# A change to a kernel

A Trainium2 kernel in raw Bass. Each change is traced through the code before it is run; then its result is given, and at the end why.

## The inputs

From the reference program:

~~~python
kernel_name = 'mk_seq_postln_d2_jaxref_r8_98fd07'
~~~

The reference program's inputs, by name, type and shape:

~~~text
L0_attn_hidden_states: float32 [1, 1024, 512]
L0_attn_w_q_down: float32 [512, 192]
L0_attn_w_q_up_nope: float32 [192, 4096]
L0_attn_w_q_up_rope: float32 [192, 2048]
L0_attn_w_kv_down: float32 [512, 64]
L0_attn_w_k_rope: float32 [512, 64]
L0_attn_w_uk: float32 [4096, 64]
L0_attn_w_uv: float32 [4096, 64]
L0_attn_w_out: float32 [4096, 512]
L0_ffn_W: float32 [512, 512]
L0_ffn_b: float32 [512]
L0_ffn_A: float32 [64, 512]
L0_ffn_B: float32 [512, 64]
L0_ffn_gate_w: float32 [4, 512]
L0_ffn_gate_b: float32 [4]
L1_attn_w_qkv: float32 [1536, 512]
L1_attn_q_ln_w: float32 [512]
L1_attn_q_ln_b: float32 [512]
L1_attn_k_ln_w: float32 [512]
L1_attn_k_ln_b: float32 [512]
L1_attn_w_out: float32 [512, 512]
L1_ffn_ln_w: float32 [512]
L1_ffn_gate_w: float32 [1792, 512]
L1_ffn_up_w: float32 [1792, 512]
L1_ffn_down_w: float32 [512, 1792]
~~~

## The kernel

This version passes the check below. Parts that the changes do not touch are left out, as marked.

~~~python
from contextlib import ExitStack
import numpy as np
import concourse.bass as bass
from concourse import mybir
F32 = mybir.dt.float32
F32R = mybir.dt.float32r
BF16 = mybir.dt.bfloat16
ACT = mybir.ActivationFunctionType
ALU = mybir.AluOpType
AX = mybir.AxisListType
P = 128
S = 1024
D = 512
ST = S // P
DK = D // P
BANK = 512
NEG = -3.0e38
H0, QL, KVL, DN, DR, DV = 32, 192, 64, 128, 64, 128
PAIRS = H0 // 2
SCALE0 = float(1.0 / np.sqrt(np.float32(DN + DR)))
SWAPS = ((slice(64, 96), slice(96, 128)), (slice(96, 128), slice(64, 96)))
# ... lines 22 to 38 left out
def from_one(eng, sem, value):
    if not (isinstance(value, int) and value <= 0):
# ... lines 41 to 67 left out
def stage_latent(nc, io, keep):
    with ExitStack() as ctx:
# ... lines 70 to 79 left out
        pj = [al.ps(f"pj{i}", [P, BANK]) for i in range(3)]
# ... lines 81 to 88 left out
        with nc.Block() as block:
# ... lines 90 to 118 left out
            def _(pe):
# ... lines 120 to 128 left out
                for n in range(2):
                    pe.wait_ge(xTl_ok, 4 * n + 4)
                    half = slice(n * BANK, (n + 1) * BANK)
# ... lines 132 to 145 left out
            def _(act):
# ... lines 147 to 149 left out
                for n in range(2):
                    half = slice(n * BANK, (n + 1) * BANK)
# ... lines 152 to 164 left out
            def _(dve):
# ... lines 166 to 173 left out
                rope = slice(64, 128)
                for n in range(2):
                    half = slice(n * BANK, (n + 1) * BANK)
                    dve.wait_ge(proj_ps, 3 * n + 1)
                    dve.tensor_tensor(k_f[rope, half], pj[0][rope, :], keep.cos[rope, half], ALU.mult).then_inc(dve_ev, 1)
                    for to, at in SWAPS:
                        dve.scalar_tensor_tensor(out=k_sw[to, half], in0=pj[0][at, :], scalar=-1.0, in1=keep.sin[at, half],
                                                 op0=ALU.mult, op1=ALU.mult).then_inc(dve_ev, 1)
                    dve.wait_ge(dve_ev, 5 * n + 3)
                    dve.tensor_tensor(k_f[rope, half], k_f[rope, half], k_sw[rope, half], ALU.add).then_inc(kf_ok, 1)
# ... lines 184 to 192 left out
def stage_mla(nc, io, keep):
    with ExitStack() as ctx:
# ... lines 195 to 201 left out
        q_f = [al.sb(f"q_f{e}", [P, S]) for e in range(2)]
        q_sw = [al.sb(f"q_sw{e}", [P, S]) for e in range(2)]
        q_h = [al.sb(f"q_h{e}", [P, S], F32R) for e in range(2)]
        q_l = [al.sb(f"q_l{e}", [P, S], F32R) for e in range(2)]
        probs = [al.sb(f"probs{i}", [P, S]) for i in range(4)]
        stat = al.sb("stat", [P, 3, 4])
        pt = [al.sb(f"pt{g}", [P, 2, 4 * (g + 1), BANK]) for g in range(2)]
# ... lines 209 to 212 left out
        mb = [al.ps(f"mb{i}", [P, BANK]) for i in range(2)]
        names = ("scores negmax exp recip pnorm pt_ps pt_ev pv olat_h wt_ps wlat_ps wlat_ev "
                 "wsplit qp qlat qadd qh ql wo_ps wo_h op").split()
        (scores, negmax, exped, recip, pnorm, pt_ps, pt_ev, pv, olat_h, wt_ps, wlat_ps, wlat_ev,
         wsplit, qp, qlat, qadd, qh_ok, ql_ok, wo_ps, woh_ok, op) = (al.sem("b_" + n) for n in names)
        mb_read = [al.sem(f"b_mb_read{i}") for i in range(2)]
        NS = 2 * ST
        groups = []
        for n in range(NS):
# ... lines 222 to 225 left out
        QUERIES = [(0, 0), (0, 1), (1, 0), (1, 1)]
        WORK = {1: [("out", 0)], 2: [("out", 1), ("up", 0)], 3: [("values", 1)], 4: [("out", 2), ("out", 3)],
                5: [("latent", 0), ("out", 4)], 6: [("out", 5), ("out", 6)], 7: [("out", 7)], 8: [("out_weights", 0)],
                9: [("query", 0)], 10: [("query", 1)], 11: [("query", 2)],
                12: [("query", 3)], 15: [("values", 0)]}
# ... lines 231 to 233 left out
        def pair_of(kind, k):
            if kind in ("up", "latent", "query"):
                return 1
            return -1 if kind == "out" or (kind, k) == ("values", 1) else 0
        def works(rnd, n=None):
            kept = (1,) if rnd == -1 else (0, 1) if rnd == 0 else (-1, 0) if rnd == PAIRS - 1 else (-1,) if rnd == PAIRS else (-1, 0, 1)
            return [w for m in range(NS) for w in WORK.get(m, ()) if pair_of(*w) in kept and n in (None, m)]
        def reads(rnd, kind, k):
            same = lambda r: [w for w in works(r) if bank(*w) == bank(kind, k)]
            if not isinstance(rnd, int):
                return rnd * len(same(1)) + (reads(1, kind, k) - len(same(1)))
            return sum(len(same(r)) for r in range(-1, rnd)) + same(rnd).index((kind, k)) + 1
        def shape_of(rnd):
            return rnd if isinstance(rnd, int) else 1
        with nc.Block() as block:
            @block.sync
            def _(sp):
                def pair(p, more):
                    if more:
                        sp.wait_ge(wt_ps, p + 1)
                        sp.wait_ge(wlat_ps, p + 1)
                        sp.wait_ge(wsplit, 4 * p + 4)
# ... lines 256 to 259 left out
                with sp.Fori(1, PAIRS - 1) as p:
                    pair(p, True)
            @block.tensor
            def _(pe):
                def bank_free(rnd, kind, k):
                    from_one(pe, mb_read[bank(kind, k)], reads(rnd, kind, k) - 1)
# ... lines 266 to 280 left out
                def query(rnd, r, k):
                    t, h = QUERIES[k]
                    if k == 0:
                        pe.wait_ge(wsplit, 4 * r + 4)
                    bank_free(rnd, "query", k)
                    cols, half = slice(t * P, (t + 1) * P), slice(h * BANK, (h + 1) * BANK)
                    three(pe, mb[k % 2][:], [
                        (wa_h[:, cols], keep.cqa_h[:, half]), (wa_h[:, cols], keep.cqa_l[:, half]),
                        (wa_l[:, cols], keep.cqa_h[:, half]), (wb_hl[:, cols], keep.cqb_hh[:, half]),
                        (wb_hl[0:64, cols], keep.cqb_l[0:64, half])]).then_inc(qp, 1)
                def score(p, n):
                    i, e = n // 2, n % 2
                    from_one(pe, exped, NS * p + n - 1)
# ... lines 294 to 296 left out
                    rows = slice(i * P, (i + 1) * P)
                    width = (i + 1) * P
                    for c0 in range(0, width, BANK):
                        w = min(BANK, width - c0)
                        keys = slice(c0, c0 + w)
# ... lines 302 to 309 left out
                def turn(p, n):
                    pe.wait_ge(pnorm, NS * p + n + 1)
                    for g, (m, j0, nb) in enumerate(groups):
                        if m == n:
                            from_one(pe, pt_ev, NG * p + g - 1)
                            for b in range(nb):
                                last = pe.transpose(tb[g % 2][:, b, :], probs[n % 4][:, (j0 + b) * P:(j0 + b + 1) * P],
                                                    keep.ident[:])
                            last.then_inc(pt_ps, 1)
                def values(rnd, p, g):
                    pe.wait_ge(pt_ev, NG * p + (8 if g == 0 else NG))
                    bank_free(rnd, "values", g)
                    for j in range(4 * (g + 1)):
                        off = max(0, j - 4 * g) * P
                        for e in range(2):
                            last = pe.matmul(mb[g][64 * e:64 * e + 64, off:BANK], keep.ckv[:, j, :],
                                             pt[g][:, e, j, off:BANK], start=(j == 0), stop=(j == 4 * g + 3))
# ... lines 327 to 333 left out
                def out(rnd, p, j):
                    if j in (0, 4):
                        pe.wait_ge(mb_read[j // 4], reads(rnd - 1 if j == 0 else rnd, "values", j // 4))
                    if j == 0:
                        pe.wait_ge(mb_read[1], reads(rnd - 1, "out_weights", 0))
                    bank_free(rnd, "out", j)
                    rows = slice(j * P, (j + 1) * P)
                    three(pe, mb[OUT_BANK[j]][:], [(ol_h[:, rows], wo_h[:]), (ol_h[:, rows], wo_l[:]),
                                             (ol_l[:, rows], wo_h[:])]).then_inc(op, 1)
                work = {"up": up, "latent": latent, "query": query, "values": values, "out_weights": out_weights, "out": out}
                def steps(rnd):
                    for n in range(NS):
                        score(rnd, n)
                        if n >= 2:
                            turn(rnd, n - 2)
                        elif not (isinstance(rnd, int) and rnd == 0):
                            turn(rnd - 1, NS - 2 + n)
                        for kind, k in works(shape_of(rnd), n):
                            work[kind](rnd, rnd + pair_of(kind, k), k)
                for kind, k in works(-1):
                    work[kind](-1, 0, k)
                steps(0)
                with pe.Fori(1, PAIRS - 1) as rnd:
                    steps(rnd)
                steps(PAIRS - 1)
                turn(PAIRS - 1, NS - 2)
                turn(PAIRS - 1, NS - 1)
                for kind, k in works(PAIRS):
                    work[kind](PAIRS, PAIRS - 1, k)
            @block.scalar
            def _(act):
                def up(rnd, r, k):
                    act.wait_ge(wt_ps, r + 1)
                    act.copy(nope_t[:].rearrange("p e c -> p (e c)"), mb[0][:, 0:2 * QL]).then_inc(mb_read[0], 1)
                def latent(rnd, r, k):
                    act.wait_ge(wlat_ps, r + 1)
                    for w, m, c, ok in ((wa_f, P, 0, wlat_ev), (wb_f, 64, P, mb_read[0])):
# ... lines 371 to 373 left out
                    act.wait_ge(mb_read[0], reads(rnd, "latent", 0))
                    act.wait_ge(wq_in, (r + 1) * (16 * NWQ))
                    from_one(act, qp, 4 * r)
                    act.copy(wa_h[:], wa_f[:]).then_inc(wsplit, 1)
                    act.copy(wb_hl[0:64, :], wb_f[:]).then_inc(wsplit, 1)
                def query(rnd, r, k):
                    e, half = QUERIES[k]
                    act.wait_ge(qp, 4 * r + k + 1)
                    act.mul(q_f[e][0:64, half * BANK:(half + 1) * BANK], mb[k % 2][0:64, :], SCALE0).then_inc(qlat, 1)
                def values(rnd, p, g):
                    act.wait_ge(pv, 2 * p + g + 1)
                    from_one(act, op, 8 * p)
                    act.copy(ol_h[:, g * BANK:(g + 1) * BANK], mb[g][:]).then_inc(olat_h, 1)
                def out_weights(rnd, p, k):
                    act.wait_ge(wo_ps, p + 1)
                    act.copy(wo_h[:], mb[1][:]).then_inc(woh_ok, 1)
                def split_query(r, e):
                    act.wait_ge(qlat, 4 * r + 2 * e + 2)
                    act.wait_ge(qadd, 4 * r + 2 * e + 2)
                    act.copy(q_h[e][:], q_f[e][:]).then_inc(qh_ok, 1)
                def exp(p, n):
                    act.wait_ge(negmax, NS * p + n + 1)
                    w, s = (n // 2 + 1) * P, n % 4
                    act.activation(probs[s][:, 0:w], sc[n % 2][:, 0:w], ACT.Exp, bias=stat[:, 0, s:s + 1],
                                   accum_out=stat[:, 1, s:s + 1]).then_inc(exped, 1)
                def turned(p, n):
                    i, e = n // 2, n % 2
                    for g, (m, j0, nb) in enumerate(groups):
                        if m == n:
                            act.wait_ge(pt_ps, NG * p + g + 1)
                            act.copy(pt[i // 4][:, e, j0:j0 + nb, (i % 4) * P:(i % 4 + 1) * P],
                                     tb[g % 2][:, 0:nb, :]).then_inc(pt_ev, 1)
                work = {"up": up, "latent": latent, "query": query, "values": values, "out_weights": out_weights}
                def steps(rnd):
                    more = not (isinstance(rnd, int) and rnd == PAIRS - 1)
                    for n in range(NS):
                        if n >= NS - 2 and more:
                            act.wait_ge(scores, NS * rnd + n + 1)
                            split_query(rnd + 1, n % 2)
                        if n >= 2:
                            turned(rnd, n - 2)
                        elif not (isinstance(rnd, int) and rnd == 0):
                            turned(rnd - 1, NS - 2 + n)
                        exp(rnd, n)
                        for kind, k in works(shape_of(rnd), n):
                            if kind in work:
                                work[kind](rnd, rnd + pair_of(kind, k), k)
                for kind, k in works(-1):
                    work[kind](-1, 0, k)
                for e in range(2):
                    split_query(0, e)
                steps(0)
                with act.Fori(1, PAIRS - 1) as rnd:
                    steps(rnd)
                steps(PAIRS - 1)
                turned(PAIRS - 1, NS - 2)
                turned(PAIRS - 1, NS - 1)
                for kind, k in works(PAIRS):
                    if kind in work:
                        work[kind](PAIRS, PAIRS - 1, k)
            @block.vector
            def _(dve):
                def query(rnd, r, k):
                    e, h = QUERIES[k]
                    rope, half = slice(64, 128), slice(h * BANK, (h + 1) * BANK)
                    dve.wait_ge(qp, 4 * r + k + 1)
                    for to, at in SWAPS:
                        dve.scalar_tensor_tensor(out=q_sw[e][to, half], in0=mb[k % 2][at, :], scalar=-SCALE0,
                                                 in1=keep.sin[at, half], op0=ALU.mult, op1=ALU.mult)
                    dve.wait_ge(qlat, 4 * r + k + 1)
                    last = dve.scalar_tensor_tensor(out=q_f[e][rope, half], in0=mb[k % 2][rope, :], scalar=SCALE0,
                                                    in1=keep.cos[rope, half], op0=ALU.mult, op1=ALU.mult)
                    last.then_inc(mb_read[k % 2], 1)
                def values(rnd, p, g):
                    dve.wait_ge(olat_h, 2 * p + g + 1)
                    half = slice(g * BANK, (g + 1) * BANK)
                    dve.tensor_tensor(ol_l[:, half], mb[g][:], ol_h[:, half].bitcast(F32), ALU.subtract).then_inc(mb_read[g], 1)
                def out_weights(rnd, p, k):
                    dve.wait_ge(woh_ok, p + 1)
                    dve.tensor_tensor(wo_l[:], mb[1][:], wo_h[:].bitcast(F32), ALU.subtract).then_inc(mb_read[1], 1)
                def out(rnd, p, j):
                    dve.wait_ge(op, 8 * p + j + 1)
                    dve.tensor_tensor(keep.x[:, j, :], mb[OUT_BANK[j]][:], keep.x[:, j, :],
                                      ALU.add).then_inc(mb_read[OUT_BANK[j]], 1)
                def split_query(r, e):
                    dve.wait_ge(qh_ok, 2 * r + e + 1)
                    dve.tensor_tensor(q_l[e][:], q_f[e][:], q_h[e][:].bitcast(F32), ALU.subtract).then_inc(ql_ok, 1)
                def row_max(p, n):
                    dve.wait_ge(scores, NS * p + n + 1)
# ... lines 463 to 474 stand in the diff
                    for n in range(NS):
                        if n == NS - 1 and more:
                            split_query(rnd + 1, 0)
                        row_max(rnd, n)
                        if n >= 1:
                            normalise(rnd, n - 1)
                        if n == NS - 1:
                            if more:
                                split_query(rnd + 1, 1)
                            normalise(rnd, n)
                        for kind, k in works(shape_of(rnd), n):
                            if kind in work:
                                work[kind](rnd, rnd + pair_of(kind, k), k)
                for kind, k in works(-1):
                    if kind in work:
                        work[kind](-1, 0, k)
                for e in range(2):
                    split_query(0, e)
                steps(0)
                with dve.Fori(1, PAIRS - 1) as rnd:
                    steps(rnd)
                steps(PAIRS - 1)
                for kind, k in works(PAIRS):
                    if kind in work:
                        work[kind](PAIRS, PAIRS - 1, k)
            @block.gpsimd
            def _(pool):
                def lower_weights(r):
                    pool.wait_ge(wsplit, 4 * r + 2)
                    pool.tensor_tensor(wa_l[:], wa_f[:], wa_h[:].bitcast(F32), ALU.subtract).then_inc(wsplit, 1)
# ... lines 505 to 524 stand in the diff
        self.st, self.mv = al.sb(name + "_st", [P, n, 6]), al.sb(name + "_mv", [P, n, 2])
        self.sd, self.rs = al.sb(name + "_sd", [P, n]), al.sb(name + "_rs", [P, n])
        self.st_ok, self.mv_ok, self.ve_ok, self.sd_ok, self.rs_ok, self.x_ok = (
            al.sem(f"{name}_{s}") for s in ("st", "mv", "ve", "sd", "rs", "x"))
    def stats(self, dve, t, x):
        dve.bn_stats(self.st[:, t, :], x).then_inc(self.st_ok, 1)
        dve.wait_ge(self.st_ok, t + 1)
        dve.bn_aggr(self.mv[:, t, :], self.st[:, t, :]).then_inc(self.mv_ok, 1)
    def variance(self, dve, eps=1e-5):
        dve.wait_ge(self.mv_ok, self.n)
        dve.tensor_scalar(self.sd[:], self.mv[:, :, 1], eps, None, ALU.add).then_inc(self.ve_ok, 1)
    def root(self, act):
        act.wait_ge(self.ve_ok, 1)
        act.activation(self.sd[:], self.sd[:], ACT.Sqrt).then_inc(self.sd_ok, 1)
    def inverse(self, dve):
        dve.wait_ge(self.sd_ok, 1)
        dve.reciprocal(self.rs[:], self.sd[:]).then_inc(self.rs_ok, 1)
        dve.wait_ge(self.rs_ok, 1)
    def apply(self, dve, t, x):
        dve.tensor_scalar(x, x, self.mv[:, t, 0:1], self.rs[:, t:t + 1], ALU.subtract, ALU.mult).then_inc(self.x_ok, 1)
RANKS = (8, 16, 32, 64)
MR = RANKS[-1]
NR = len(RANKS)
CLIP = 8.0
HD1 = 16
SCALE1 = HD1 ** -0.5
def stage_route(nc, io, keep):
    with ExitStack() as ctx:
        al = Alloc(nc, ctx)
        w_f, ag_f, b_f = al.sb("c_w", [P, DK, D]), al.sb("c_ag", [MR + NR, D]), al.sb("c_b", [P, DK, MR])
        bias, gate_b = al.sb("c_bias", [P, D]), al.sb("c_gate_b", [P, NR])
        wT_h, wT_l = al.sb("wT_h", [P, DK, D], F32R), al.sb("wT_l", [P, DK, D], F32R)
        agT_h, agT_l = al.sb("agT_h", [P, DK, MR + NR], F32R), al.sb("agT_l", [P, DK, MR + NR], F32R)
        bT_h, bT_l = al.sb("bT_h", [MR, DK, P], F32R), al.sb("bT_l", [MR, DK, P], F32R)
        xT_h, xT_l = al.sb("x1T_h", [P, DK, S], F32R), al.sb("x1T_l", [P, DK, S], F32R)
        ag = al.sb("ag", [P, ST, MR + NR])
        ag_t = al.sb("ag_t", [MR + NR, S])
        top, less, gate = al.sb("top", [P, ST]), al.sb("less", [P, ST, NR]), al.sb("gate", [P, ST, NR])
        loT_h, loT_l = al.sb("loT_h", [MR, ST, P], F32R), al.sb("loT_l", [MR, ST, P], F32R)
        tr = [al.ps(f"c_tr{i}", [P, DK, P]) for i in range(2)]
        pag = [al.ps(f"c_ag{i}", [P, 4, MR + NR]) for i in range(2)]
        po = [al.ps(f"c_po{i}", [P, D]) for i in range(4)]
        n1, n2 = Norm(al, "n1", ST), Norm(al, "n2", ST)
        names = "w_in b_in tr_ps tr_h tr_l ag_ps ag_ev route biased out_ps out_ev"
        w_in, b_in, tr_ps, tr_h, tr_l, ag_ps, ag_ev, route, biased, out_ps, out_ev = (
            al.sem("c_" + n) for n in names.split())
        jobs = [([w_f[:, t, k * P:(k + 1) * P] for k in range(DK)], (wT_h, wT_l), slice(t * P, (t + 1) * P)) for t in range(DK)]
        jobs += [([ag_f[:, k * P:(k + 1) * P] for k in range(DK)], (agT_h, agT_l), slice(0, MR + NR))]
        jobs += [([b_f[:, t, :] for t in range(DK)], (bT_h, bT_l), slice(0, P))]
        JX = len(jobs)
        jobs += [([keep.x[:, j, k * P:(k + 1) * P] for k in range(DK)], (xT_h, xT_l), slice(j * P, (j + 1) * P)) for j in range(ST)]
        JL = len(jobs)
        jobs += [([ag[:, 4 * n + t, 0:MR] for t in range(4)], (loT_h[:, 4 * n:4 * n + 4], loT_l[:, 4 * n:4 * n + 4]),
                  slice(0, P)) for n in range(2)]
        def shape(n):
            src, dst, cols = jobs[n]
            return src[0].shape[0], src[0].shape[1]
        with nc.Block() as block:
            @block.sync
            def _(sp):
                sp.dma_start(w_f[:], io["L0_ffn_W"].rearrange("(t p) n -> p t n", p=P)).then_inc(w_in, 16)
                sp.dma_start(ag_f[0:MR, :], io["L0_ffn_A"]).then_inc(w_in, 16)
                sp.dma_start(ag_f[MR:MR + NR, :], io["L0_ffn_gate_w"]).then_inc(w_in, 16)
                sp.dma_start(b_f[:], io["L0_ffn_B"].rearrange("(t p) n -> p t n", p=P)).then_inc(w_in, 16)
                sp.dma_start(bias[:], io["L0_ffn_b"].partition_broadcast(P)).then_inc(b_in, 16)
                sp.dma_start(gate_b[:], io["L0_ffn_gate_b"].partition_broadcast(P)).then_inc(b_in, 16)
                sp.dma_start(keep.wqkv, io["L1_attn_w_qkv"].rearrange("(t p) n -> p t n", p=P)).then_inc(keep.wqkv_in, 16)
                for n, name in enumerate(("q_ln_w", "q_ln_b", "k_ln_w", "k_ln_b")):
                    sp.dma_start(keep.qk_ln[:, n, :], io["L1_attn_" + name].partition_broadcast(P)).then_inc(keep.ln_in, 16)
            @block.tensor
            def _(pe):
                def turn(n):
                    rows, cols = shape(n)
                    if n >= 2:
                        pe.wait_ge(tr_l, n - 1)
                    for b, src in enumerate(jobs[n][0]):
                        last = pe.transpose(tr[n % 2][0:cols, b, 0:rows], src, keep.ident[0:rows, 0:rows])
                    last.then_inc(tr_ps, 1)
                pe.wait_ge(w_in, 64)
                for n in range(JX):
# ... lines 605 to 608 left out
                for n in range(2):
                    pe.wait_ge(tr_l, JX + 4 * n + 4)
                    half = slice(n * BANK, (n + 1) * BANK)
# ... lines 612 to 622 left out
                def ffn(j, start):
                    cols = slice(j * P, (j + 1) * P)
# ... lines 625 to 648 left out
            def _(act):
# ... lines 650 to 659 left out
                for n in range(2):
                    act.wait_ge(ag_ps, n + 1)
                    act.copy(ag_t[:, n * BANK:(n + 1) * BANK], po[n][0:MR + NR, :]).then_inc(ag_ev, 1)
# ... lines 663 to 669 left out
            def _(dve):
# ... lines 671 to 690 left out
                for j in range(ST):
                    last = dve.tensor_tensor(ag[:, j, MR:MR + NR], ag[:, j, MR:MR + NR], gate_b[:], ALU.add)
# ... lines 693 to 696 left out
                dve.tensor_tensor(less[:], scores, top[:].unsqueeze(2).to_broadcast([P, ST, NR]), ALU.is_lt).then_inc(route, 1)
                dve.wait_ge(route, 3)
                for r in range(1, NR - 1):
                    dve.tensor_tensor(less[:, :, r], less[:, :, r], less[:, :, r - 1], ALU.mult).then_inc(route, 1)
                    dve.wait_ge(route, 3 + r)
                for r in range(1, NR):
                    c0, c1 = RANKS[r - 1], RANKS[r]
                    dve.tensor_tensor(ag[:, :, c0:c1], ag[:, :, c0:c1],
                                      less[:, :, r - 1:r].to_broadcast([P, ST, c1 - c0]), ALU.mult).then_inc(route, 1)
                for n in range(JL, JL + 2):
                    split(n)
                for j in range(ST):
                    dve.wait_ge(out_ps, j + 1)
                    dve.wait_ge(biased, j + 1)
                    dve.tensor_tensor(keep.x[:, j, :], po[j % 4][:], keep.x[:, j, :], ALU.add).then_inc(out_ev, 1)
# ... lines 712 to 718 left out
            def _(pool):
                pool.wait_ge(b_in, 32)
                for j in range(ST):
                    pool.wait_ge(tr_ps, JX + j + 1)
                    pool.tensor_tensor(keep.x[:, j, :], keep.x[:, j, :], bias[:], ALU.add).then_inc(biased, 1)
def stage_qkv(nc, io, keep):
    with ExitStack() as ctx:
# ... lines 726 to 735 left out
        jobs = [([keep.x[:, j, k * P:(k + 1) * P] for k in range(DK)], xT_h, xT_l, slice(j * P, (j + 1) * P)) for j in range(ST)]
        jobs += [([keep.wqkv[:, t, k * P:(k + 1) * P] for k in range(DK)], wT_h, wT_l, slice(t * P, (t + 1) * P)) for t in range(NW)]
        order = [(j, c) for c in range(2) for j in range(ST)] + [(j, 2) for j in range(ST)]
        dest = (keep.q, keep.k, keep.v)
        with nc.Block() as block:
# ... lines 741 to 745 left out
            def _(pe):
# ... lines 747 to 753 left out
                for n, (j, c) in enumerate(order):
# ... lines 755 to 758 left out
                    rows, cols = slice(j * P, (j + 1) * P), slice(c * D, (c + 1) * D)
# ... lines 760 to 771 left out
            def _(dve):
# ... lines 773 to 775 left out
                for n, (j, c) in enumerate(order):
# ... lines 777 to 783 left out
                    if c == 2:
# ... lines 785 to 790 left out
                        dve.scalar_tensor_tensor(out=keep.q[:, j, :], in0=keep.q[:, j, :], scalar=SCALE1,
                                                 in1=keep.qk_ln[:, 0, :], op0=ALU.mult, op1=ALU.mult).then_inc(scaled_q, 1)
                        dve.wait_ge(scaled_q, j + 1)
                        dve.scalar_tensor_tensor(out=keep.q[:, j, :], in0=keep.qk_ln[:, 1, :], scalar=SCALE1,
                                                 in1=keep.q[:, j, :], op0=ALU.mult, op1=ALU.add).then_inc(done, 1)
            @block.gpsimd
            def _(pool):
                pool.wait_ge(keep.ln_in, 64)
                for j in range(ST):
                    pool.wait_ge(nq.x_ok, 2 * j + 1)
                    pool.tensor_tensor(keep.k[:, j, :], keep.k[:, j, :], keep.qk_ln[:, 2, :], ALU.mult).then_inc(scaled_k, 1)
                    pool.wait_ge(scaled_k, j + 1)
                    pool.tensor_tensor(keep.k[:, j, :], keep.k[:, j, :], keep.qk_ln[:, 3, :], ALU.add).then_inc(done, 1)
H1 = 32
HG = 4
# ... lines 806 to 825 left out
def chunk_cols(c):
    j, half = CHUNKS[c]
    first = max(j * P, half * BANK)
    return first, (half + 1) * BANK - first
# ... lines 830 to 843 left out
def stage_alibi(nc, io, keep):
    with ExitStack() as ctx:
# ... lines 846 to 850 left out
        RING = 3
        probs = [al.sb(f"l1_probs{i}", [P, HG, BANK]) for i in range(RING)]
# ... lines 853 to 859 left out
        banks = al.ps("l1_banks", [P, SLOTS + 1, BANK])
        pv = banks[:, SLOTS, :]
        turn_k, turn_q = (banks[:, 2 * n:2 * n + 2, :].rearrange("p b c -> p (b c)") for n in range(2))
        names = ("ones zeros zeros0 built vx_ok t_ps qT_ok kT_ok scores maxed nmaxh split rows_ps rows_in sE exped pv_ps oT_ok "
                 "back recip tr_free")
        (ones, zeros, zeros0, built, vx_ok, t_ps, qT_ok, kT_ok, scores, maxed, nmaxh_ok, split, rows_ps, rows_in, sE, exped, pv_ps,
         oT_ok, back_ps, recip, tr_free) = (al.sem("e_" + n) for n in names.split())
# ... lines 867 to 870 left out
        def cols(w, g, j=slice(None)):
            return w[:, j, bass.ds(g * (HG * HD1), HG * HD1)].rearrange("p j (h c) -> p j h c", h=HG)
        def rows(h):
            return slice(64 * (h % 2), 64 * (h % 2) + 64)
# ... lines 875 to 880 left out
        with nc.Block() as block:
            @block.sync
            def _(sp):
# ... lines 884 to 893 left out
                def phase(g, u, more):
                    maxima(g + 1, 1 - u)
                    if more:
# ... lines 897 to 910 left out
            def _(pe):
                def build(g, u, first=False):
                    pe.wait_ge(x_in, 32 * g + 32)
                    pe.wait_ge(built, BUILT * g + BUILT)
                    for b, dsts in enumerate(((sm[0], sm[1]), (turn_k, turn_q))):
                        for src, dst in zip((kx, qx), dsts):
                            if dst is turn_k and not first:
                                pe.wait_ge(tr_free, 2 * g - 2 if not (isinstance(g, int) and g == 1) else 1)
                            if dst is turn_q and not first and not (isinstance(g, int) and g == 1):
# ... lines 920 to 925 left out
                def m(g, u, n):
# ... lines 927 to 933 left out
                    for c0 in range(0, width, BANK):
                        c1 = min(width, c0 + BANK)
# ... lines 936 to 959 left out
                def values(g, u, c):
# ... lines 961 to 967 left out
                    for h in range(HG):
                        last = pe.matmul(pv[32 * h:32 * h + 32, q0 - half * BANK:q0 - half * BANK + w], vx[u][:, j, h, :],
                                         probs[c % RING][:, h, 0:w], start=(j == 0), stop=(j == 4 * half + 3))
# ... lines 971 to 1000 left out
            def _(act):
# ... lines 1002 to 1006 left out
                def out(g, half):
                    act.wait_ge(pv_ps, NC * g + (NC if half else first_half))
                    act.copy(oT[:, half * BANK:(half + 1) * BANK], pv).then_inc(oT_ok, 1)
                def phase(g, u, with_m, with_build):
                    for n in range(E_STEPS):
# ... lines 1012 to 1016 left out
                        act.activation(probs[c % RING][:, h, 0:w], banks[:, n % SLOTS, 0:w], ACT.Exp).then_inc(exped, 1)
# ... lines 1018 to 1028 left out
            def _(dve):
# ... lines 1030 to 1048 left out
                def normalise(g):
                    dve.wait_ge(back_ps, g + 1)
                    byhead = turn_q.rearrange("p (j h c) -> p j h c", j=ST, h=HG)
                    dve.reciprocal(rsum[:], byhead[:, :, :, HD1]).then_inc(recip, 1)
                    dve.wait_ge(recip, g + 1)
                    dve.tensor_tensor(cols(keep.attn, g), byhead[:, :, :, 0:HD1],
                                      rsum[:].unsqueeze(3).to_broadcast([P, ST, HG, HD1]), ALU.mult).then_inc(tr_free, 1)
                def phase(g, u, with_m, with_build):
# ... lines 1057 to 1062 left out
                    normalise(g)
# ... lines 1064 to 1066 left out
                for j in (slice(4, 8), slice(0, 4)):
# ... lines 1068 to 1083 left out
            def _(pool):
                def group(g, u):
# ... lines 1086 to 1089 left out
                    for j in (slice(4, 8), slice(0, 4)):
# ... lines 1091 to 1117 left out
def gated_weight(keep, t, c):
    if isinstance(t, int):
# ... lines 1120 to 1123 left out
def load_gated(sp, io, keep, t):
    r = slice(t * P, (t + 1) * P)
# ... lines 1126 to 1133 left out
def stage_gated(nc, io, keep, upto=9):
    with ExitStack() as ctx:
# ... lines 1136 to 1147 left out
        with ExitStack() as c1:
# ... lines 1149 to 1152 left out
            jobs = [([keep.wo_f[:, t, k * P:(k + 1) * P] for k in range(DK)], woT_h, woT_l, slice(t * P, (t + 1) * P))
                    for t in range(DK)]
            jobs += [([keep.attn[:, j, k * P:(k + 1) * P] for k in range(DK)], xT_h, xT_l, slice(j * P, (j + 1) * P)) for j in range(ST)]
            JX = len(jobs)
            jobs += [([keep.attn[:, j, k * P:(k + 1) * P] for k in range(DK)], xT_h, xT_l, slice(j * P, (j + 1) * P)) for j in range(ST)]
# ... lines 1158 to 1161 left out
            with nc.Block() as block:
# ... lines 1163 to 1169 left out
                def _(pe):
# ... lines 1171 to 1189 left out
                    for j in range(ST):
# ... lines 1191 to 1193 left out
                        rows = slice(j * P, (j + 1) * P)
# ... lines 1195 to 1238 left out
                def _(dve):
# ... lines 1240 to 1243 left out
                    def project(j):
                        dve.wait_ge(out_ps, j + 1)
                        dve.tensor_tensor(keep.x[:, j, :], po[j % 4][:], keep.x[:, j, :], ALU.add).then_inc(out_ev, 1)
# ... lines 1247 to 1251 left out
                    def norm(half):
# ... lines 1253 to 1256 left out
                        dve.tensor_tensor(rms[half][:], var, rs, ALU.mult).then_inc(ms_ok, 1)
                        dve.wait_ge(ms_ok, 3 * half + 1)
                        dve.tensor_tensor(rms[half][:], rms[half][:], rs, ALU.mult).then_inc(ms_ok, 1)
                        dve.wait_ge(ms_ok, 3 * half + 2)
                        dve.tensor_scalar(rms[half][:], rms[half][:], 1e-5, None, ALU.add).then_inc(ms_ok, 1)
                    def scale(half):
# ... lines 1263 to 1267 left out
                        for t in range(HT):
                            j = HT * half + t
                            dve.scalar_tensor_tensor(out=keep.attn[:, j, :], in0=keep.x[:, j, :], scalar=rms_inv[half][:, t:t + 1],
                                                     in1=lnw[:], op0=ALU.mult, op1=ALU.mult).then_inc(nx, 1)
# ... lines 1272 to 1296 left out
        ex, den = al.sb("ex", [P, BANK]), al.sb("den", [P, BANK])
        act_f = al.sb("act_f", [P, BANK])
        a_h = [al.sb(f"a_h{i}", [P, BANK], F32R) for i in range(2)]
        a_l = [al.sb(f"a_l{i}", [P, BANK], F32R) for i in range(2)]
        pg, pu = ([al.ps(f"h_{n}{i}", [P, BANK]) for i in range(2)] for n in "gu")
        pd = [al.ps(f"h_d{i}", [P, D]) for i in range(4)]
        STEPS = 2 * IT
        with nc.Block() as block:
# ... lines 1305 to 1314 left out
            def tile(t, c):
                return gated_weight(keep, t % IT if isinstance(t, int) else t, c)
            def last_step(n):
                return isinstance(n, int) and n == STEPS - 1
            @block.tensor
            def _(pe):
                def down_part(n, u, first, last):
# ... lines 1322 to 1325 left out
                    for j in range(4):
                        rows = slice(j * P, (j + 1) * P)
# ... lines 1328 to 1330 left out
                def step(half, n, t, u):
                    cols = slice(half * BANK, (half + 1) * BANK)
                    pe.wait_ge(guh, 2 * n + 2)
                    pe.wait_ge(gul, 2 * n + 2)
                    if not (isinstance(n, int) and n < 2):
                        pe.wait_ge(af_ok, n - 1)
                    for c, dst in ((0, pg[u]), (1, pu[u])):
                        terms = []
                        for k in range(DK):
                            b = slice(k * P, (k + 1) * P)
# ... lines 1341 to 1343 left out
                    if isinstance(n, int) and n == 0:
                        return
                    if isinstance(n, int) and n == IT + 1:
                        pe.wait_ge(fin, 4)
                    before = t - 1 if isinstance(t, int) else None
# ... lines 1349 to 1352 left out
            def _(act):
# ... lines 1354 to 1358 left out
                def step(half, n, t, u):
                    if not last_step(n):
                        if not (isinstance(n, int) and n == 0):
# ... lines 1362 to 1364 left out
                    if not (isinstance(n, int) and n == 0):
# ... lines 1366 to 1369 left out
                    if not last_step(n):
                        if not (isinstance(n, int) and n == 0):
# ... lines 1372 to 1394 left out
            def _(dve):
                def finish(half):
                    dve.wait_ge(down, (half + 1) * IT)
                    for j in range(4):
                        x = keep.x[:, 4 * half + j, :]
                        dve.tensor_tensor(x, pd[j][:], x, ALU.add).then_inc(fin, 1)
                        dve.wait_ge(fin, 4 * half + j + 1)
                        n4.stats(dve, 4 * half + j, x)
                def step(half, n, t, u):
                    dve.wait_ge(ex_ok, n + 1)
                    dve.tensor_scalar(den[:], ex[:], 1.0, None, ALU.add).then_inc(den_ok, 1)
# ... lines 1406 to 1408 left out
                    dve.tensor_tensor(act_f[:], pg[u][:], den[:], ALU.mult).then_inc(sil_ok, 1)
                    dve.wait_ge(sil_ok, n + 1)
                    dve.wait_ge(gu, 2 * n + 2)
                    dve.tensor_tensor(act_f[:], pu[u][:], act_f[:], ALU.mult).then_inc(af_ok, 1)
                    dve.wait_ge(ah_ok, n + 1)
                    dve.tensor_tensor(a_l[u][:], act_f[:], a_h[u][:].bitcast(F32), ALU.subtract).then_inc(al_ok, 1)
                    if isinstance(n, int) and n == IT:
# ... lines 1416 to 1497 left out
~~~

## The check

Each version is built for the chip and then run in the instruction-level simulator with its race detector on. The run must end, and the outputs must be finite and agree with the reference within bounds. A version can fail by a data race, a semaphore race, a deadlock, NaN or inf, wrong values, a read of memory that it has not written, or a refusal by the build. The simulator fills memory that was never written with NaN and refuses most reads of bytes that still belong to an earlier tile. The race detector takes semaphore waits and drains, with what follows from them, as order. Queue order serves between TensorE's matmuls and transposes, except in the row-tile case below; on another engine it does not order a compute instruction's write after an earlier compute instruction's read, whatever the distance. It also counts as data races, when nothing orders them, two engines on one PSUM bank and 32-partition quadrant, reads included; two matmuls from different row tiles of one tiling mode into one bank and quadrant; and two Pool instructions in which different Q7 cores both read or both write the same 16 partitions, the cores being counted from each operand's start partition. A wait on an engine's compute instruction covers its earlier compute instructions. Most reads of SBUF or PSUM bytes last written under another tensor's name are refused, padding included.

## Change 1, to the kernel above

~~~diff
--- before.py
+++ after.py
@@ -463,12 +463,9 @@
                     dve.tensor_reduce(stat[:, 0, n % 4:n % 4 + 1], sc[n % 2][:, 0:(n // 2 + 1) * P], AX.X, ALU.max,
                                       negate=True).then_inc(negmax, 1)
                 def normalise(p, n):
-                    s, w = n % 4, (n // 2 + 1) * P
+                    s = n % 4
                     dve.wait_ge(exped, NS * p + n + 1)
                     dve.reciprocal(stat[:, 2, s:s + 1], stat[:, 1, s:s + 1]).then_inc(recip, 1)
-                    dve.wait_ge(recip, NS * p + n + 1)
-                    dve.tensor_scalar(probs[s][:, 0:w], probs[s][:, 0:w], stat[:, 2, s:s + 1], None,
-                                      ALU.mult).then_inc(pnorm, 1)
                 work = {"query": query, "values": values, "out_weights": out_weights, "out": out}
                 def steps(rnd):
                     more = not (isinstance(rnd, int) and rnd == PAIRS - 1)
@@ -505,20 +502,37 @@
                     pool.wait_ge(wsplit, 4 * r + 3)
                     pool.tensor_tensor(wb_hl[64:128, :], wb_f[:], wb_hl[0:64, :].bitcast(F32),
                                        ALU.subtract).then_inc(wsplit, 1)
-                def queries(rnd, r):
-                    for k in range(4):
-                        e, h = QUERIES[k]
-                        half = slice(h * BANK, (h + 1) * BANK)
-                        pool.wait_ge(mb_read[k % 2], reads(rnd, "query", k))
-                        pool.tensor_tensor(q_f[e][64:128, half], q_f[e][64:128, half], q_sw[e][64:128, half],
-                                           ALU.add).then_inc(qadd, 1)
+                def query(rnd, r, k):
+                    e, h = QUERIES[k]
+                    half = slice(h * BANK, (h + 1) * BANK)
+                    pool.wait_ge(mb_read[k % 2], reads(rnd, "query", k))
+                    pool.tensor_tensor(q_f[e][64:128, half], q_f[e][64:128, half], q_sw[e][64:128, half],
+                                       ALU.add).then_inc(qadd, 1)
+                def normalise(p, n):
+                    s, w = n % 4, (n // 2 + 1) * P
+                    pool.wait_ge(recip, NS * p + n + 1)
+                    pool.tensor_tensor(probs[s][:, 0:w], probs[s][:, 0:w], stat[:, 2, s:s + 1].to_broadcast([P, w]),
+                                       ALU.mult).then_inc(pnorm, 1)
+                def steps(rnd):
+                    more = not (isinstance(rnd, int) and rnd == PAIRS - 1)
+                    for n in range(NS):
+                        normalise(rnd, n)
+                        if more and n == 7:
+                            pool.wait_ge(pnorm, NS * rnd + n + 1)
+                            lower_weights(rnd + 1)
+                            pool.wait_ge(wsplit, 4 * rnd + 8)
+                        if more and 9 <= n < 13:
+                            pool.wait_ge(pnorm, NS * rnd + n + 1)
+                            query(rnd, rnd + 1, n - 9)
+                            pool.wait_ge(qadd, 4 * rnd + n - 4)
                 lower_weights(0)
-                queries(-1, 0)
-                lower_weights(1)
-                queries(0, 1)
+                for k in range(4):
+                    query(-1, 0, k)
+                pool.wait_ge(qadd, 4)
+                steps(0)
                 with pool.Fori(1, PAIRS - 1) as rnd:
-                    lower_weights(rnd + 1)
-                    queries(rnd, rnd + 1)
+                    steps(rnd)
+                steps(PAIRS - 1)
 class Norm:
     def __init__(self, al, name, n):
         self.n = n
~~~

### Trace

1. Inventory, in diff order.
 - Hunk 1, VectorE `normalise`: drops `w`, the wait on `recip` and the in-place scaling of `probs[s]` with its `pnorm` increment. The reciprocal into `stat[:, 2, s]` stays.
 - Hunk 2, GpSimd: `queries` becomes a per-k `query`. A new `normalise` waits on `recip`, multiplies `probs[s][:, 0:w]` by a broadcast `stat[:, 2, s:s+1]` and increments `pnorm`. A new `steps` interleaves it with `lower_weights` (n = 7) and `query` (n = 9..12), with self-waits on `pnorm`, `wsplit` and `qadd`. The schedule becomes prologue, `steps(0)`, loop over 1..14, `steps(15)`.

2. Legality of the new operands. `probs` and `stat` are SBUF tensors from `al.sb`, F32, so GpSimd's lack of a PSUM port is not touched. `stat[:, 2, s:s+1]` is [P, 1] and is broadcast to [P, w], the form already used in `less[:, :, r - 1:r].to_broadcast(...)`. At n = 0, w = 128; at n = 15, w = 1024, the full `probs` row. All operands start at partition 0. Shapes agree, and the product is the one VectorE formed.

3. Producer order for `normalise`. VectorE waits `exped >= 16p+n+1`, then `reciprocal(...).then_inc(recip, 1)`. GpSimd waits `recip >= 16p+n+1`. ScalarE's exp write of `probs[s]` and its sum therefore precede the GpSimd read through two waits. TensorE's `turn` still waits `pnorm >= 16p+n+1`, and only GpSimd raises `pnorm`, once per n. Counts: p = 0, n = 0 gives 1; p = 15, n = 15 gives 256.

4. Can `reciprocal` n+4 overwrite `stat[:, 2, s]` while GpSimd still reads it for n? Take n = 0 and 4. VectorE waits `exped >= 5`. ScalarE issues exp(4) after `turned(p, 2)`, which waits `pt_ps`; TensorE's `turn(2)` waits `pnorm >= 3`, and that covers GpSimd's normalise(0). The group list is partly left out, but `pt_ev >= 8` for i = 0..3, e = 0..1 fits one group per early n. Across a round, exp(rnd, 0) follows `turned(rnd - 1, 14)`, which needs GpSimd's 14, so slot 0's last user, n = 12, is finished. The same chain keeps exp(n+4) off `probs[s]` while TensorE reads it.

5. The waits that left with hunk 1. The `recip` self-wait guarded only VectorE's read of its own reciprocal, and that read moved. Does another VectorE pair rely on it?
 - `stat[:, 1, s]` is rewritten by exp(n+4) after `negmax` n+4, whose instruction follows reciprocal(n).
 - `row_max` n+4 rewrites `stat[:, 0, s]` after VectorE waited `exped` for n.
 - VectorE query rewrites `q_f` rope rows that `split_query` read in the round before. In the new round VectorE waits `exped` for n = 0, and that exp waited a `negmax` issued after both splits, so the read is ordered.
 - `keep.x[:, j]` in `out`: `op` comes from TensorE after `bank_free`, which counts the earlier `mb_read`.
 None of these chains contains the removed wait.

6. `pnorm` also used to cover earlier VectorE work for TensorE. `score(n)` waits `exped` up to n-2, and that exp waited `negmax`, so `sc[n % 2]` has been read by both engines. The `out` operands `ol_l` and `wo_l` come through `mb_read` waits, and bank reuse through `bank_free`. Lines 294 to 296 of `score` are left out; they are not changed.

7. GpSimd against itself. The Trainium skill's GPSIMD page says consecutive Pool instructions are no barrier between cores. `wb_hl[64:128]` and `q_f[e][64:128]` start at 64, so core 0 serves 64..79 there, while in `normalise` and `wa_l` core 4 does.
 - Round rnd, n = 7: `pnorm >= 16rnd+8` precedes `lower_weights`. Inside it, the wait at `4r+3` separates `wa_l` from `wb_hl`. Then `wsplit >= 4rnd+8`, which is 4(rnd+1)+4, finishes the `wb_hl` write before normalise(8).
 - n = 9: `pnorm >= 16rnd+10`, query 0, then `qadd >= 4rnd+5`. n = 12: query 3, then `4rnd+8`. Each is exactly that query's count.
 - Prologue: `wb_hl` and the four queries write 64..127 with the same core assignment; `qadd >= 4` closes them before normalise(0).
 Every change of core mapping has a wait.

8. Is any wait meetable by different increments? `wsplit` has two ScalarE and two GpSimd increments per r. ScalarE's next pair needs `qp >= 4r`, and TensorE's query needs all four. So `4rnd+8` can be reached only by all four. `recip`, `pnorm` and `qadd` have one incrementing engine each.

9. Deadlock, middle round rnd = 5. GpSimd at n = 7 needs recip(7), which VectorE issues in step 8 after row_max(8). Then `wsplit >= 26` needs ScalarE's `latent` of step 5, already before exp(7). TensorE's step 9 runs score(9), `turn(7)` (needs normalise(7)), then query 0, which waits `wsplit >= 28`, raised directly after normalise(7). No part needs step 9.
 GpSimd at n = 9 needs recip(9), from VectorE step 10. VectorE's own query 0 in step 9 needs `qp` and `qlat`, which need GpSimd only through its step 7, so it does not wait for GpSimd at n = 9. Its `mb_read` is raised before recip(9).

10. Tail of the round. ScalarE at n = 14 needs `qadd >= 4r+2`, GpSimd's step 10, fed by recip(10) from VectorE step 11. At n = 15 it needs `4r+4`, GpSimd's step 12, fed by recip(12) from VectorE step 13 (row_max(13), exp(12)). Both lie before the waiting instructions. VectorE's second split precedes normalise(15), but ScalarE's split precedes exp(15) and needs only step 12. No cycle.

11. Ends. `more` is false at rnd = 15, so no pair 16 is asked for. The loop covers pairs 2..15 as before, `steps(0)` pair 1, the prologue pair 0. The late `lower_weights` still protects `wa_f`: ScalarE's next `latent` waits `wlat_ps`, issued by TensorE after a query that waited `wsplit`. Late `query` adds to `q_f` finish before `split_query`, which waits `qadd`.

12. Weighing. No data hazard, count error or cycle was found. The riskiest new access is GpSimd's read of `stat[:, 2, s]` against the reciprocal four steps later. It is closed by `pe.wait_ge(pnorm, NS * p + n + 1)` with ScalarE's `pt_ps` wait before exp. The core-mapping changes are closed by the `pnorm`, `wsplit` and `qadd` waits. The forecast is that the version passes.

Verdict before the run: it passes the check (chance of passing: 88 in 100).

### Result

The version passed the check. It also gave the right result on a Trainium2 chip.

## Why change 1 passed

A near version failed with a data race:

~~~text
RaceCondition: Serialization hazard (Pool instruction with Q7 core 0 writing SBUF partitions 64-79 then Pool instruction with Q7 core 4 writing SBUF partitions 64-79): the earlier instruction is Pool instruction #30 and engine Pool is only synchronized with Pool instructions through #29 when the current instruction issues; two Q7 cores both reading, or both writing, the same 16 SBUF partitions at the same time can corrupt data and hang the Pool engine (seen on trn2 hardware). Make the Pool engine wait for the earlier instruction's completion before it issues the current one.
Earlier instruction:
[cut]
~~~

From that version to this one:

~~~diff
--- before.py
+++ after.py
@@ -512,5 +512,5 @@
                     s, w = n % 4, (n // 2 + 1) * P
                     pool.wait_ge(recip, NS * p + n + 1)
-                    pool.tensor_scalar(probs[s][:, 0:w], probs[s][:, 0:w], stat[:, 2, s:s + 1], None,
+                    pool.tensor_tensor(probs[s][:, 0:w], probs[s][:, 0:w], stat[:, 2, s:s + 1].to_broadcast([P, w]),
                                        ALU.mult).then_inc(pnorm, 1)
                 def steps(rnd):
@@ -519,10 +519,15 @@
                         normalise(rnd, n)
                         if more and n == 7:
+                            pool.wait_ge(pnorm, NS * rnd + n + 1)
                             lower_weights(rnd + 1)
+                            pool.wait_ge(wsplit, 4 * rnd + 8)
                         if more and 9 <= n < 13:
+                            pool.wait_ge(pnorm, NS * rnd + n + 1)
                             query(rnd, rnd + 1, n - 9)
+                            pool.wait_ge(qadd, 4 * rnd + n - 4)
                 lower_weights(0)
                 for k in range(4):
                     query(-1, 0, k)
+                pool.wait_ge(qadd, 4)
                 steps(0)
                 with pool.Fori(1, PAIRS - 1) as rnd:
~~~

The easiest place to break is the change of Q7 cores on GpSimd. By the settled rule, cores count from the operand's start partition, so `wb_hl[64:128, :]` and `q_f[e][64:128, half]` put core 0 on partitions 64-79, while `normalise`, starting at partition 0, puts core 4 there. The GPSIMD page of the Trainium skill says consecutive Pool instructions are no barrier between cores.

The near version lacks the five added waits, and its message reports core 0 writing 64-79, then core 4 writing 64-79, with Pool synchronized only through #29. The printed part of the message names no tensors. The likely pair is the `wb_hl` subtraction of `lower_weights(1)` and normalise(8) of round 0: the wait `4 * r + 3` covers `wa_l` (#29), nothing covers `wb_hl` (#30), and recip(8) does not depend on it. `pool.wait_ge(wsplit, 4 * rnd + 8)` closes that pair, and `pool.wait_ge(qadd, 4 * rnd + n - 4)` does the same after each query. The prologue pair is less likely: recip(0) already follows `split_query(0, 1)`, which waits `qadd >= 4`. The swap of `tensor_scalar` for `tensor_tensor` does not alter the core map.

The trace in hindsight. The forecast was right. Step 7 decided it: it derives the two core maps and recounts each wait, with 4rnd+8 finishing `wb_hl` before normalise(8) and 4rnd+5 to 4rnd+8 finishing the queries. That is the hazard the near version's message reports. Recounting the others, step 3's 256, step 9's 26 and 28, and step 10's order of steps 10 and 12 before 14 and 15 all agree with the code. Step 4 guessed at the left-out group list, and step 11's `wa_f` order rests on the left-out body of `latent` on TensorE. The pass settles the doubts about cycles and slot reuse under the checker, and the chip run gave the right result.

To carry over. When work starting at partition 0 is interleaved on GpSimd with work starting at partition 64 and both read or both write the same 16 partitions, check that at each change of start partition a semaphore wait, direct or through other engines' waits, is counted high enough to cover the earlier instruction's completion, or that an explicit drain stands there.
